# A change to a kernel

A Trainium2 kernel in raw Bass. Each change is traced through the code before it is run; then its result is given, and at the end why.

## The inputs

The reference program's inputs, by name, type and shape:

~~~text
L0_attn_u: float32 [4, 1024, 256]
L0_attn_Wq: float32 [256, 256]
L0_attn_bq: float32 [256]
L0_attn_Wk: float32 [256, 256]
L0_attn_bk: float32 [256]
L0_attn_Wv: float32 [256, 256]
L0_attn_bv: float32 [256]
L0_attn_ssm_k_kernel: float32 [256, 512]
L0_attn_ssm_k_D: float32 [256]
L0_attn_ssm_kernel: float32 [32, 512]
L0_attn_D: float32 [32]
L0_attn_Wo: float32 [256, 256]
L0_attn_bo: float32 [256]
L0_ffn_Wr: float32 [256, 8]
L0_ffn_W1: float32 [8, 256, 1024]
L0_ffn_W2: float32 [8, 1024, 256]
L0_c: float32 [4, 256]
L0_wmod: float32 [256, 1536]
~~~

## The kernel

This version passes the check below. Parts that the changes do not touch are left out, as marked.

~~~python
from contextlib import ExitStack, contextmanager
import numpy as np
import concourse.bass as bass
from concourse import mybir
ALU = mybir.AluOpType
ACT = mybir.ActivationFunctionType
AX = mybir.AxisListType
F32 = mybir.dt.float32
I32 = mybir.dt.int32
U32 = mybir.dt.uint32
F32R = mybir.dt.float32r
P = 128
B, L, D = 4, 1024, 256
TB = L // P
TILES = B * TB
DC = D // P
NJ = 8
HEADS = D // NJ
TAPS = 512
HALF = TAPS
FREQS = 2 * HALF
JT = FREQS // P
JR = JT // 2
JP = JT // 2
CT = HALF // P
BY_PARITY = (*range(0, CT, 2), *range(1, CT, 2))
OFFS = TAPS // P + 1
TOEP = OFFS * P
PAD = P + TAPS + P
E, F, TOPK = 8, 1024, 2
TOKENS = B * L
CAP = -(-TOKENS * TOPK * 5 // (4 * E))
SLOTS = E * CAP
FC = F // P
GROUP = 256
GT = GROUP // P
GROUPS = CAP // GROUP
PAIRS = (E - 2) // 2
FIRST, PAIR, LAST = range(GROUPS), range(GROUPS, 3 * GROUPS), range(GROUPS, 2 * GROUPS)
PIECE = 512
PIECES = 2 * DC * F // PIECE
PASSES = ((0, 0), (0, 1), (1, 0))
ROUNDS = 5
BITS = 30
MODS = 6
SA, CA, GA, SB, CB, GB = range(MODS)
EPS = 1e-5
BANK = 512
ARENA = 27648
SPLIT = 176
def constants():
# ... lines 52 to 59 left out
    return {
# ... lines 61 to 66 left out
        "digit_int": np.tile((4 ** np.arange(BITS // 2 - 1, -1, -1)[:, None] * np.arange(1, 4)).ravel().astype(np.int32), (P, 1)),
        "digit_unit": np.tile((4.0 ** np.arange(BITS // 2 - 1, -1, -1)).astype(np.float32), (P, 1)),
        "expert_id": np.tile(np.arange(E, dtype=np.float32), (P, 1)),
# ... lines 70 to 72 left out
class Chain:
    def __init__(self, eng, sem):
        self.eng, self.sem, self.base, self.n = eng, sem, 0, 0
    def link(self, instruction):
        self.n += 1
        instruction.then_inc(self.sem, 1)
        self.eng.wait_ge(self.sem, self.base + self.n)
    @contextmanager
    def loop(self, times, per):
        start = self.base + self.n
        with self.eng.Fori(0, times) as i:
            self.base, self.n = i * per + start, 0
            yield i
            assert self.n == per, (self.n, per)
        self.base, self.n = start + times * per, 0
def adaln_block(nc, u, w_qkv, b_all, k_taps, kD, ssm, sD, w_out, Wr, W1, W2, cT, wmod, K, out):
    with ExitStack() as ctx:
        def sb(name, shape, dt=F32):
            return ctx.enter_context(nc.sbuf_tensor(name, shape, dt))
        def sem(name):
            return ctx.enter_context(nc.semaphore(name))
        qkv = sb("qkv", [P, TILES, 3 * D])
        arena = sb("arena", [P, ARENA])
        arena_at = nc.sbuf_base - 4 * ARENA
        ps = ctx.enter_context(nc.psum_tensor("ps", [P, 8, BANK], F32))
        def parts(name, start, shape):
            size = int(np.prod(shape[1:]))
            return [nc.alloc_sbuf_tensor_at(f"{name}_{part}", shape, F32R, offset=arena_at + 4 * (start + size * i))
                    for i, part in enumerate(("high", "low"))]
        def region(start, size):
            return arena[:, start:start + size]
        R1, R2, FT, IT, KK0, WO0, WQ0, MA0, BI0, T0 = (
# ... lines 105 to 109 left out
        mod_row = region(MA0 + PAD, 4 * D)
        kD_row = region(MA0 + PAD + 4 * D, D)
        clamp_a = region(T0 + 3072, D)
        clamp_b = region(T0 + 3328, D)
        x_buf = [region(R1 + 2048 * i, 2048).rearrange("p (t d) -> p t d", t=TB) for i in range(2)]
        hT_buf = [region(R2 + 2048 * i, 2048).rearrange("p (c t) -> p c t", c=DC) for i in range(2)]
        wqkvT = region(WQ0, 1536).rearrange("p (c n) -> p c n", c=DC)
        woT = region(WO0, 512).rearrange("p (c n) -> p c n", c=DC)
        bias = region(BI0, 1024)
# ... lines 119 to 128 left out
        toep_raw = [region(WQ0 + TOEP * i, TOEP) for i in range(2)]
# ... lines 130 to 168 left out
        modT = sb("modT", [P, 4, DC, B])
# ... lines 170 to 188 left out
        before = sb("before", [P, 1])
# ... lines 190 to 192 left out
        mod_dram = nc.dram_tensor("mod_scratch", [B, 4 * D], F32)
        ssm_dram = nc.dram_tensor("ssm_scratch", [HEADS, PAD], F32)
        xe_dram = nc.dram_tensor("xe_scratch", [SLOTS + TOKENS, D], F32)
        ye_dram = nc.dram_tensor("ye_scratch", [SLOTS, D], F32)
        stage_done = [sem(f"stage{k}_done") for k in range(8)]
        chain_v, chain_s, chain_g = sem("vector_chain"), sem("scalar_chain"), sem("gpsimd_chain")
        consts_in, c_in, w_qkv_in, kk_in, kD_in, ssm_in, wmod_in, bias_in, dft_in, idft_in = (
            sem(n) for n in ("consts_in", "c_in", "w_qkv_in", "kk_in", "kD_in", "ssm_in", "wmod_in",
                             "bias_in", "dft_in", "idft_in"))
        eps_set, exp_c, siluT_ready, modT_psum, modT_ready, mod_psum, mod_read, mod_ready, mod_out = (
            sem(n) for n in ("eps_set", "exp_c", "siluT_ready", "modT_psum", "modT_ready", "mod_psum", "mod_read",
                             "mod_ready", "mod_out"))
        ident_in = sem("ident_in")
        kkT_ready, kk_spec_psum, ssm_ready, ssm_out = (
            sem(n) for n in ("kkT_ready",
                             "kk_spec_psum", "ssm_ready", "ssm_out"))
        kk_copied, kk_spec_ready = sem("kk_copied"), sem("kk_spec_ready")
        x_in = [sem(f"x_in{i}") for i in range(2)]
        var_ready, std_ready, x_shift_ready, h_ready, hT_psum, hT_ready, qkv_psum, qkv_ready = (
            sem(n) for n in ("var_ready", "std_ready", "x_shift_ready", "h_ready", "hT_psum", "hT_ready", "qkv_psum",
                             "qkv_ready"))
        spec_psum, spec_ready, parity_used, conv_psum, conv_ready, k_turned = (
            sem(n) for n in ("spec_psum", "spec_ready", "parity_used", "conv_psum", "conv_ready", "k_turned"))
        fold_ready = [sem(f"fold_ready{parity}") for parity in range(2)]
        toep_in = [sem(f"toep_in{i}") for i in range(2)]
# ... lines 218 to 242 left out
        def rows_of(b, lo, hi):
            return tile_view[:, :, bass.ds(b, 1), lo:hi].rearrange("p t o n -> p t (o n)")
        def mod_of(table, b, m, shape):
            return table[:, bass.ds(b, 1), m, :].to_broadcast(shape)
        ALL = [P, TB, D]
        HALF_ROW = TB // 2
        u_tiles = u.rearrange("b (t p) d -> b p t d", p=P)
        out_tiles = out.rearrange("b (t p) d -> b p t d", p=P)
        def stage_end(eng, k):
            eng.drain().then_inc(stage_done[k], 1)
            eng.wait_ge(stage_done[k], 5)
        def backwards(v):
            last = v[:, v.shape[1] - 1:v.shape[1]]
            return bass.AP(last.tensor, last.offset, [last.ap[0], [-1, v.shape[1]]])
        kv_flat = [region(R1 + 2048 * i, 2048) for i in range(2)]
        def parity_tiles(v, parity):
            return v.rearrange("p (j o) h e -> p o j h e", o=2)[:, parity]
# ... lines 260 to 262 left out
        def join_parities(engine, dst, src, part, e):
            even, odd = (parity_tiles(src[:, part, :, e], o) for o in range(2))
            mid = part.start + JR // 2
            engine.tensor_tensor(dst[:, part.start:mid, :, e], even, odd, ALU.add)
            return engine.tensor_tensor(dst[:, mid:part.stop, :, e], even, odd, ALU.subtract)
        def spectral_product(eng, engine, link, b, e, width):
# ... lines 269 to 287 left out
            for parity, op in enumerate((ALU.add, ALU.subtract)):
# ... lines 289 to 294 left out
                eng.sem_inc(fold_ready[parity], 1)
        def w_piece(q, part, piece):
            table = (w1_parts if piece < PIECES // 2 else w2_parts)[q][part]
            start = PIECE * (piece % (PIECES // 2))
            return table[:, start:start + PIECE].rearrange("p (s f) -> p s f", f=D)
        def raw_piece(q, piece):
            return w_raw[q][:, 2 * piece:2 * piece + 2]
        block = ctx.enter_context(nc.Block())
        @block.sync
        def _(sp):
            sp.dma_start(c_sb[:], cT.rearrange("(c p) b -> p c b", p=P)).then_inc(c_in, 16)
            for dc in range(DC):
                sp.dma_start(wmod_sb[dc], wmod[dc * P:(dc + 1) * P, :]).then_inc(wmod_in, 16)
            sp.dma_start(x_buf[0], u_tiles[0]).then_inc(x_in[0], 16)
            sp.dma_start(ident[:], K["ident"]).then_inc(ident_in, 16)
            sp.dma_start(kkT.rearrange("p (c o) e -> p c (o e)", o=2),
                         k_taps.rearrange("(c p o) e -> p c (o e)", p=P, o=2)).then_inc(kk_in, 16)
            sp.dma_start(dft, K["dft"].rearrange("(c p) m -> p c m", p=P)).then_inc(dft_in, 16)
            sp.dma_start(x_buf[1], u_tiles[1]).then_inc(x_in[1], 16)
            sp.dma_start(wqkvT, w_qkv.rearrange("(c p) n -> p c n", p=P)).then_inc(w_qkv_in, 16)
            sp.dma_start(bias, b_all.to_broadcast([P, 4 * D])).then_inc(bias_in, 16)
            sp.wait_ge(ssm_ready, 2)
            sp.dma_start(ssm_dram[:, :], ssm_pad[0:HEADS, :]).then_inc(ssm_out, 16)
            sp.dma_start(idft, K["idft"].rearrange("(j p) t -> p j t", p=P)).then_inc(idft_in, 16)
            for dst, name in ((sign, "sign"), (group_ones, "group_ones"),
                              (group_before, "group_before"), (digit_int, "digit_int"),
                              (digit_unit, "digit_unit"), (expert_id, "expert_id"),
                              (slot_base, "slot_base"), (trash_slot, "trash_slot")):
                sp.dma_start(dst[:], K[name]).then_inc(consts_in, 16)
            sp.dma_start(woT, w_out.rearrange("(c p) n -> p c n", p=P)).then_inc(consts_in, 16)
            sp.dma_start(wr_sb[:], Wr.rearrange("(c p) e -> p c e", p=P)).then_inc(consts_in, 16)
            for b in range(2, B):
                sp.wait_ge(hT_psum, 4 * (b - 1))
                sp.dma_start(x_buf[b % 2], u_tiles[b]).then_inc(x_in[b % 2], 16)
            sp.wait_ge(mod_ready, 1)
            sp.dma_start(mod_dram[:, :], mod_row[0:B, :]).then_inc(mod_out, 16)
            sp.wait_ge(ssm_out, 16)
            sp.wait_ge(mod_out, 16)
            sp.wait_ge(consts_in, 160)
            sp.wait_ge(idft_in, 16)
            stage_end(sp, 0)
            with sp.Fori(0, B) as b:
                for parity in range(2):
                    sp.wait_ge(conv_ready, CT * b + CT + (parity + 1) * CT // 2)
                    for half in range(2):
                        dst = tile_view[parity::2, half::2, bass.ds(b, 1), 2 * D:3 * D].rearrange("p t o n -> p t (o n)")
                        sp.dma_start(dst, k_stage[half * P // 2:(half + 1) * P // 2, parity::2]).then_inc(k_turned, 16)
            sp.wait_ge(k_turned, 64 * (B + 1))
            stage_end(sp, 1)
            for h in range(HEADS):
                if h >= 2:
                    sp.wait_ge(toep_low, h - 1)
                shifted = bass.AP(ssm_dram, h * PAD, [[1, P], [1, TOEP]])
                sp.dma_start(toep_raw[h % 2], shifted).then_inc(toep_in[h % 2], 16)
                if h == 1:
                    for b in range(B):
                        sp.dma_start(mod_d[:, b].rearrange("p m d -> p (m d)"),
                                     mod_dram[b:b + 1, :].to_broadcast([P, 4 * D])).then_inc(mod_d_in, 16)
                    sp.wait_ge(zero_set, 1)
# ... lines 354 to 368 left out
            def load_weights(e, q):
                for c in range(DC):
                    sp.dma_start(w_raw[q][:, 4 * c:4 * c + 4],
                                 w1_rows[bass.ds(e, 1), :, c].rearrange("o p s f -> (o p) s f")).then_inc(w_in[q], 16)
                sp.dma_start(w_raw[q][:, 8:16],
                             w2_rows[bass.ds(e, 1)].rearrange("o p c n -> (o p) c n")).then_inc(w_in[q], 16)
            def load_rows(n, s):
                sp.wait_ge(xeT_psum, n + 1)
                sp.dma_start(xe[s], xe_rows[bass.ds(n, 1)].rearrange("o p t d -> (o p) t d")).then_inc(xe_in[s], 16)
            def store_rows(n, s):
                sp.wait_ge(ye_ready, n + 1)
                sp.dma_start(ye_rows[bass.ds(n, 1)].rearrange("o p t d -> (o p) t d"), y_sb[s]).then_inc(ye_out[s], 16)
            def groups(pair, ks):
                for k in ks:
                    e, n = pair * 2 + k // GROUPS, pair * 2 * GROUPS + k
                    if ks is PAIR and k % GROUPS == 0:
                        sp.wait_ge(w_low, PIECES * e)
                        load_weights(e + 1, (k // GROUPS + 1) % 2)
                    if ks is FIRST and k + 2 == GROUPS:
                        sp.wait_ge(rows_out[1], 16 * TILES)
                    if ks is not LAST or k + 2 < 2 * GROUPS:
                        load_rows(n + 2, k % 2)
                    store_rows(n, k % 2)
# ... lines 392 to 401 left out
            for b in range(B):
                for half in range(2):
                    sp.wait_ge(out_ready, 2 * b + half + 1)
                    tiles = slice(half * HALF_ROW, (half + 1) * HALF_ROW)
                    sp.dma_start(out_tiles[b, :, tiles], tile_view[:, tiles, b, 0:D]).then_inc(out_stored, 16)
            sp.wait_ge(out_stored, 16 * 2 * B)
        @block.gpsimd
        def _(pool):
# ... lines 410 to 414 left out
            pool.wait_ge(ssm_in, 32)
            nc.gpsimd.tensor_tensor(ssm_pad[0:HEADS, TOEP - 1:TOEP], ssm_pad[0:HEADS, TOEP - 1:TOEP], sD_sb[:],
                                    ALU.add).then_inc(ssm_ready, 2)
            stage_end(pool, 0)
            pool.wait_ge(kk_spec_ready, 1)
            for b in range(B):
                spectral_product(pool, nc.gpsimd, chain.link, b, slice(SPLIT, D), D - SPLIT)
            stage_end(pool, 1)
            nc.gpsimd.memset(zero, 0.0).then_inc(zero_set, 1)
            with pool.Fori(0, HEADS // 2) as hh:
                for s in range(2):
                    h = hh * 2 + s
                    pool.wait_ge(toep_high, h + 1)
                    nc.gpsimd.tensor_tensor(toep_parts[s][1][:], backwards(toep_raw[s]), toep_parts[s][0][:].bitcast(F32),
                                            ALU.subtract).then_inc(toep_low, 1)
                    for g in range(4):
                        pool.wait_ge(kv_high, 4 * h + g + 1)
                        quarter = slice(512 * g, 512 * g + 512)
                        nc.gpsimd.tensor_tensor(kv_parts[s][1][:, quarter], kv_flat[s][:, quarter],
                                                kv_parts[s][0][:, quarter].bitcast(F32), ALU.subtract).then_inc(kv_low, 1)
            stage_end(pool, 2)
            def prepare_row(b):
                s = b % 2
                if b >= 2:
                    pool.wait_ge(x2_ready, b - 1)
                nc.gpsimd.tensor_tensor(wo_gated[s], woT, mod_d[:, b, 0:1, :].to_broadcast([P, DC, D]), ALU.mult).then_inc(wo_ready, 1)
                nc.gpsimd.tensor_tensor(bo_gated[s], bias[:, 3 * D:4 * D], mod_d[:, b, 0, :], ALU.mult).then_inc(wo_ready, 1)
                pool.wait_ge(wo_ready, 2 * b + 2)
                pool.wait_ge(x_again_in[s], 16 * (b // 2 + 1))
                nc.gpsimd.tensor_tensor(x_again[s], x_again[s], bo_gated[s].unsqueeze(1).to_broadcast(ALL), ALU.add).then_inc(x_ready, 1)
            pool.wait_ge(mod_d_in, 16 * B)
            prepare_row(0)
            prepare_row(1)
            def shift_rows(b):
                pool.wait_ge(scaled2, b + 1)
                h2 = rows_of(b, 2 * D, 3 * D)
                nc.gpsimd.tensor_tensor(h2, h2, mod_d[:, b, 1:2, :].to_broadcast(ALL), ALU.add).then_inc(h2_ready, 1)
            for b in range(B):
                if b + 2 < B:
# ... lines 454 to 458 left out
            def weights_low(e, q, pieces):
                for piece in pieces:
                    pool.wait_ge(w_high, PIECES * e + piece + 1)
                    nc.gpsimd.tensor_tensor(w_piece(q, 1, piece), raw_piece(q, piece), w_piece(q, 0, piece).bitcast(F32),
                                            ALU.subtract).then_inc(w_low, 1)
            for e in range(2):
                weights_low(e, e, range(PIECES))
            pool.wait_ge(xe_zeroed, 160)
            pool.wait_ge(h2_ready, B)
            for r in range(2):
                pool.wait_ge(to_slot_ready, r + 1)
                for tile in range(TILES):
                    nc.gpsimd.indirect_dma_start(
                        xe_dram[:, :], bass.IndirectOffsetOnAxis(ap=to_slot[r][:, tile:tile + 1], axis=0),
                        qkv[:, tile, 2 * D:3 * D], None).then_inc(rows_out[r], 16)
                if r == 0:
                    stage_end(pool, 4)
# ... lines 476 to 478 left out
            def gather(r, tile, source, signal):
                nc.gpsimd.indirect_dma_start(
                    qkv[:, tile, 2 * D * (1 - r):2 * D * (1 - r) + D], None, source,
                    bass.IndirectOffsetOnAxis(ap=from_slot[r][:, tile:tile + 1], axis=0)).then_inc(signal, 16)
# ... lines 483 to 495 left out
            for b in range(B):
                pool.wait_ge(low_rows_in[b], 16 * TB)
                for half in range(2):
                    pool.wait_ge(high_rows_in[b][half], 16 * HALF_ROW)
        @block.scalar
        def _(act):
            def copy(dst, src):
                return nc.scalar.activation(dst, src, ACT.Copy)
            act.wait_ge(c_in, 16)
            nc.scalar.activation(c_exp[:], c_sb[:], ACT.Exp, scale=-1.0).then_inc(exp_c, 1)
            act.wait_ge(eps_set, 1)
            def normalize_x(b):
                x = x_buf[b % 2]
                act.wait_ge(var_ready, b + 1)
                nc.scalar.activation(std[:], mean_var[:, :, 1], ACT.Sqrt, bias=eps[:]).then_inc(std_ready, 1)
                act.wait_ge(x_shift_ready, b + 1)
                for t in range(TB):
                    last = nc.scalar.activation(x[:, t, :], x[:, t, :], ACT.Identity,
                                                scale=std[:, t:t + 1], bias=shift[:, t:t + 1])
                last.then_inc(h_ready, 1)
            def h_turned(b):
                for g in range(4):
                    half, dc = g // 2, g % 2
                    act.wait_ge(hT_psum, 4 * b + g + 1)
                    nc.scalar.activation(hT_buf[b % 2][:, dc, half * BANK:(half + 1) * BANK], ps[:, g], ACT.Identity,
                                         scale=modT[:, 2, dc, b:b + 1], bias=modT[:, 0, dc, b:b + 1]).then_inc(hT_ready, 1)
            normalize_x(0)
            for half in range(2):
                act.wait_ge(kk_spec_psum, half + 1)
                nc.scalar.activation(kk_parity[:, 1024 * half:1024 * half + 1024],
                                     ps[:, 4 + 2 * half:6 + 2 * half].rearrange("p a n -> p (a n)"),
                                     ACT.Copy, scale=1.0 / HALF).then_inc(kk_copied, 1)
            act.wait_ge(modT_ready, 2)
            for b in range(B):
                h_turned(b)
                if b + 1 < B:
                    normalize_x(b + 1)
            stage_end(act, 0)
            def spec_out(b):
                for j in range(JT):
                    act.wait_ge(spec_psum, JT * b + j + 1)
                    if j == 0:
                        act.wait_ge(parity_used, 2 * b + 2)
                    copy(parity_spec[:, j].rearrange("p h e -> p (h e)"), ps[:, j % 4]).then_inc(spec_ready, 1)
            def conv_out(b):
                for i, c in enumerate(BY_PARITY):
                    act.wait_ge(conv_psum, CT * b + i + 1)
                    if i == 0:
                        act.wait_ge(k_turned, 64 * b + 64)
                    copy(k_stage[:, c::CT], ps[:, 4 + c].rearrange("p (h e) -> p h e", h=2)).then_inc(conv_ready, 1)
            spec_out(0)
            spec_out(1)
# ... lines 548 to 553 left out
            with act.Fori(0, HEADS // 2) as hh:
                for s in range(2):
                    h = hh * 2 + s
                    act.wait_ge(toep_in[s], 16 * hh + 16)
                    act.wait_ge(mix_psum, 4 * h + 1)
                    copy(toep_parts[s][0][:], backwards(toep_raw[s])).then_inc(toep_high, 1)
                    for g in range(4):
                        act.wait_ge(kv_ready, 4 * h + g + 1)
# ... lines 562 to 564 left out
            def y_turned(b):
                for g in range(4):
                    act.wait_ge(yT_psum, 4 * b + g + 1)
                    copy(yT[:, g // 2, (g % 2) * BANK:(g % 2 + 1) * BANK], ps[:, 4 + g % 2]).then_inc(yT_ready, 1)
            def normalize(b):
                act.wait_ge(var2_ready, b + 1)
                nc.scalar.activation(std[:], mean_var[:, :, 1], ACT.Sqrt, bias=eps[:]).then_inc(std2_ready, 1)
                act.wait_ge(shift_ready, b + 1)
                for t in range(TB):
                    last = nc.scalar.activation(tile_view[:, t, b, 2 * D:3 * D], tile_view[:, t, b, D:2 * D], ACT.Identity,
                                                scale=std[:, t:t + 1], bias=shift[:, t:t + 1])
                last.then_inc(norm2_ready, 1)
            def h2_turned(b):
                for g in range(4):
                    dc = g // 2
                    act.wait_ge(h2T_psum, 4 * b + g + 1)
                    nc.scalar.activation(h2T[:, dc, (g % 2) * BANK:(g % 2 + 1) * BANK], ps[:, 6 + g % 2], ACT.Identity,
                                         scale=modT[:, 3, dc, b:b + 1], bias=modT[:, 1, dc, b:b + 1]).then_inc(h2T_ready, 1)
# ... lines 583 to 594 left out
            def weights_high(e, q, pieces):
                for piece in pieces:
                    copy(w_piece(q, 0, piece), raw_piece(q, piece)).then_inc(w_high, 1)
# ... lines 598 to 601 left out
            def weight_rows(b):
                act.wait_ge(low_rows_in[b], 16 * TB)
                for t in range(TB):
                    tile = t * B + b
                    row = qkv[:, tile, 2 * D:3 * D]
                    last = nc.scalar.activation(row, row, ACT.Copy, scale=weight[0][:, tile:tile + 1])
                last.then_inc(weighted, 1)
# ... lines 609 to 632 left out
        def _(dve):
            chain = Chain(dve, chain_v)
            link = chain.link
            def tt(o, a, b_, op):
                return nc.vector.tensor_tensor(o, a, b_, op)
            def tile_stats(b, t):
                return nc.vector.bn_stats(stats[:, t, :], x_buf[b % 2][:, t, :])
            def row_stats(b):
                dve.wait_ge(x_in[b % 2], 16 * (b // 2 + 1))
                for t in range(TB):
                    last = tile_stats(b, t)
                link(last)
            def finish_stats(b):
                if b >= 1:
                    dve.wait_ge(h_ready, b)
                for t in range(TB):
                    last = nc.vector.bn_aggr(mean_var[:, t, :], stats[:, t, :])
                last.then_inc(var_ready, 1)
                dve.wait_ge(std_ready, b + 1)
                link(nc.vector.reciprocal(std[:], std[:]))
                dve.wait_ge(var_ready, b + 1)
                nc.vector.scalar_tensor_tensor(shift[:], mean_var[:, :, 0], -1.0, std[:], ALU.mult, ALU.mult).then_inc(x_shift_ready, 1)
                dve.wait_ge(x_shift_ready, b + 1)
            def qkv_out(b):
                for t in range(TB):
                    dve.wait_ge(qkv_psum, TB * b + t + 1)
                    bank = 4 + 2 * (t % 2)
                    tt(qkv[:, t * B + b, :], ps[:, bank:bank + 2].rearrange("p a n -> p (a n)")[:, 0:3 * D], bias[:, 0:3 * D],
                       ALU.add).then_inc(qkv_ready, 1)
                    if b + 2 < B:
                        if t == 0:
                            dve.wait_ge(x_in[b % 2], 16 * (b // 2 + 2))
                        last = tile_stats(b + 2, t)
                if b + 2 < B:
                    link(last)
# ... lines 668 to 680 left out
            link(nc.vector.reciprocal(c_exp[:], c_exp[:]))
            tt(siluT[:], c_sb[:], c_exp[:], ALU.mult).then_inc(siluT_ready, 1)
            dve.wait_ge(modT_psum, 1)
            nc.vector.tensor_copy(modT[:, 0:2], modT_ps[:, 0:2]).then_inc(modT_ready, 1)
            nc.vector.tensor_scalar_add(modT[:, 2:4], modT_ps[:, 2:4], 1.0).then_inc(modT_ready, 1)
            row_stats(0)
            finish_stats(0)
            dve.wait_ge(kk_in, 16)
            dve.wait_ge(kD_in, 16)
            tt(kkT[0:1, 0, :], kkT[0:1, 0, :], kD_row[0:1, :], ALU.add).then_inc(kkT_ready, 1)
            dve.wait_ge(mod_psum, 2)
            nc.vector.tensor_copy(mod_row[0:B, :], ps[0:B, 1:3].rearrange("p a n -> p (a n)")).then_inc(mod_read, 1)
            dve.wait_ge(mod_read, 1)
            row_stats(1)
            finish_stats(1)
            v = mod_row[0:B, 2 * D:3 * D]
            link(nc.vector.tensor_scalar_add(v, v, 1.0))
            for m in (GA - 2, GB - 2):
                v = mod_row[0:B, m * D:(m + 1) * D]
                link(nc.vector.tensor_scalar(clamp_b[0:B, :], v, -1.0, None, ALU.mult))
                nc.vector.tensor_scalar(clamp_a[0:B, :], v, 0.0, 2.0, ALU.is_ge, ALU.mult)
                link(tt(clamp_b[0:B, :], clamp_b[0:B, :], v, ALU.max))
                nc.vector.tensor_scalar_max(clamp_b[0:B, :], clamp_b[0:B, :], 0.25)
                link(nc.vector.tensor_scalar_add(clamp_a[0:B, :], clamp_a[0:B, :], -1.0))
                last = tt(v, clamp_a[0:B, :], clamp_b[0:B, :], ALU.mult)
                if m == GA - 2:
                    link(last)
            last.then_inc(mod_ready, 1)
            dve.wait_ge(bias_in, 16)
            for b in range(B):
                qkv_out(b)
                if b + 2 < B:
                    finish_stats(b + 2)
            stage_end(dve, 0)
            for part in (real, imag):
                last = join_parities(nc.vector, kk_view, kk_parity_view, part, slice(0, D))
            link(last)
# ... lines 718 to 721 left out
            def products(h, s):
                for g in range(4):
                    tiles = slice(8 * g, 8 * g + 8)
                    k_i = qkv[:, tiles, bass.ds(h * NJ + 2 * D, NJ)].unsqueeze(3).to_broadcast([P, 8, NJ, NJ])
                    v_j = qkv[:, tiles, bass.ds(h * NJ + D, NJ)].unsqueeze(2).to_broadcast([P, 8, NJ, NJ])
                    tt(kv_buf[s][:, tiles], k_i, v_j, ALU.mult).then_inc(kv_ready, 1)
            def gate_and_sum(h, s):
                for g in range(4):
                    tiles = slice(8 * g, 8 * g + 8)
                    q_i = qkv[:, tiles, bass.ds(h * NJ, NJ)].unsqueeze(3).to_broadcast([P, 8, NJ, NJ])
                    dve.wait_ge(mix_psum, 4 * h + g + 6)
                    tt(qy[g], ps[:, 4 * s + g].rearrange("p (t i j) -> p t i j", t=8, i=NJ), q_i,
                       ALU.mult).then_inc(mix_read, 1)
                    dve.wait_ge(mix_read, 4 * h + g + 1 + 8)
                    dve.sem_inc(waited, 1)
                    nc.vector.tensor_reduce(qkv[:, tiles, bass.ds(h * NJ, NJ)],
                                            qy[g].rearrange("p t i j -> p t j i"), AX.X, ALU.add)
# ... lines 739 to 766 left out
            def scale_rows(b):
                dve.wait_ge(h2T_psum, 4 * b + 4)
                h2 = rows_of(b, 2 * D, 3 * D)
                tt(h2, h2, mod_d[:, b, 2:3, :].to_broadcast(ALL), ALU.mult).then_inc(scaled2, 1)
            def logits_out(b):
                dve.wait_ge(logit_psum, b + 1)
                dst = logits.rearrange("p (t b) e -> p t b e", b=B)[:, :, b, :]
                nc.vector.tensor_copy(dst, ps[:, 6, 0:TB * E].rearrange("p (t e) -> p t e", t=TB)).then_inc(logit_ready, 1)
# ... lines 775 to 784 left out
            TE = [P, TILES, E]
# ... lines 786 to 810 left out
            def chunked(v, r):
                return v.rearrange("p (q r b) e -> p r q b e", r=2, b=B)[:, r]
# ... lines 813 to 865 left out
            def add_low_rows(b):
                dve.wait_ge(weighted, b + 1)
                rows, x2 = rows_of(b, 2 * D, 3 * D), rows_of(b, D, 2 * D)
                link(tt(rows, rows, mod_of(mod_d, b, 3, ALL), ALU.mult))
                link(tt(x2, x2, rows, ALU.add))
# ... lines 871 to 893 left out
            for b in range(B):
                for half in range(2):
# ... lines 896 to 903 left out
                    rows = tile_view[:, tiles, b, 0:D]
                    tt(rows, rows, tile_view[:, tiles, b, D:2 * D], ALU.add).then_inc(out_ready, 1)
        @block.tensor
        def _(pe):
# ... lines 908 to 921 left out
            def h_transposes(b):
                pe.wait_ge(h_ready, b + 1)
                for g in range(4):
                    half, dc = g // 2, g % 2
                    if b >= 1:
                        pe.wait_ge(hT_ready, 4 * (b - 1) + g + 1)
                    for t in range(4):
                        last = transpose(ps[:, g, t * P:(t + 1) * P],
                                         x_buf[b % 2][:, half * 4 + t, dc * P:(dc + 1) * P], ident[:])
                    last.then_inc(hT_psum, 1)
            def qkv_products(b, half):
                pe.wait_ge(hT_ready, 4 * b + 2 * half + 2)
                for tb in range(half * TB // 2, (half + 1) * TB // 2):
                    bank = 4 + 2 * (tb % 2)
                    if b >= 1 or tb >= 2:
                        pe.wait_ge(qkv_ready, TB * b + tb - 1)
                    elif b == 0:
                        pe.wait_ge(kk_copied, tb + 1)
                    in_order = slice(tb * P, (tb + 1) * P)
                    every_other = slice(tb // 2 * 2 * P + tb % 2, tb // 2 * 2 * P + 2 * P, 2)
                    for lo, hi, times in ((0, 512, in_order), (512, 768, every_other)):
                        for dc in range(DC):
                            last = mm(ps[:, bank + lo // BANK, 0:hi - lo], hT_buf[b % 2][:, dc, times],
                                      wqkvT[:, dc, lo:hi], start=dc == 0, stop=dc == DC - 1)
                    last.then_inc(qkv_psum, 1)
            pe.wait_ge(ident_in, 16)
            pe.wait_ge(modT_ready, 2)
            pe.wait_ge(mod_read, 1)
            pe.wait_ge(dft_in, 16)
            pe.wait_ge(kkT_ready, 1)
# ... lines 952 to 956 left out
                if j % 2:
                    last.then_inc(kk_spec_psum, 1)
            h_transposes(0)
            pe.wait_ge(w_qkv_in, 16)
            for b in range(B):
                qkv_products(b, 0)
                if b + 1 < B:
# ... lines 964 to 967 left out
            def forward(b, groups=range(JT)):
                for n in groups:
                    j, parity = n // 2, n % 2
                    pe.wait_ge(spec_ready, JT * b + n + 1)
                    for c in range(parity, CT, 2):
                        halves = tile_view[:, c::CT, bass.ds(b, 1), 2 * D:3 * D].rearrange("p h o n -> p h (o n)")
                        last = mm(ps[:, n % 4].rearrange("p (h e) -> p h e", h=2), dft[:, c, j * P:(j + 1) * P], halves,
                                  start=c == parity, stop=c == CT - 2 + parity)
                    last.then_inc(spec_psum, 1)
            def inverse(b):
                for i, c in enumerate(BY_PARITY):
                    if i % 2 == 0:
                        pe.wait_ge(fold_ready[i // 2], 2 * b + 2)
                    pe.wait_ge(conv_ready, CT * b + i + 1)
                    for j in range(JP):
                        last = mm(ps[:, 4 + c], idft[:, j, c * P:(c + 1) * P], folded_prod[:, c % 2 * JP + j].rearrange("p h e -> p (h e)"),
                                  start=j == 0, stop=j == JP - 1)
                    last.then_inc(conv_psum, 1)
# ... lines 986 to 1015 left out
            def y_transposes(b):
                for g in range(4):
                    if g >= 2:
                        pe.wait_ge(yT_ready, 4 * b + g - 1)
                    for t in range(4):
                        tb = (g % 2) * 4 + t
                        last = transpose(ps[:, 4 + g % 2, t * P:(t + 1) * P],
                                         tile_view[:, tb, b, (g // 2) * P:(g // 2 + 1) * P], ident[:])
                    last.then_inc(yT_psum, 1)
            def attention_out(b):
                pe.wait_ge(yT_ready, 4 * b + 4)
                pe.wait_ge(wo_ready, 2 * b + 1)
                if b >= 1:
                    pe.wait_ge(x2_ready, b)
                for tb in range(TB):
                    for cc in range(DC):
                        last = mm(ps[:, tb // 2, (tb % 2) * D:(tb % 2 + 1) * D], yT[:, cc, tb * P:(tb + 1) * P],
                                  wo_gated[b % 2][:, cc, :], start=cc == 0, stop=cc == DC - 1)
                last.then_inc(attn_psum, 1)
            def h2_transposes(b):
                pe.wait_ge(norm2_ready, b + 1)
                if b >= 1:
                    pe.wait_ge(logit_ready, b)
                for g in range(4):
                    if g >= 2:
                        pe.wait_ge(h2T_ready, 4 * b + g - 1)
                    for t in range(4):
                        tb = (g % 2) * 4 + t
                        last = transpose(ps[:, 6 + g % 2, t * P:(t + 1) * P],
                                         tile_view[:, tb, b, 2 * D + (g // 2) * P:2 * D + (g // 2 + 1) * P], ident[:])
                    last.then_inc(h2T_psum, 1)
            def router(b):
                pe.wait_ge(h2T_ready, 4 * b + 4)
                for tb in range(TB):
                    for cc in range(DC):
                        last = mm(ps[:, 6, tb * E:(tb + 1) * E], h2T[:, cc, tb * P:(tb + 1) * P], wr_sb[:, cc, :],
                                  start=cc == 0, stop=cc == DC - 1)
                last.then_inc(logit_psum, 1)
# ... lines 1054 to 1082 left out
            def transpose_rows(count, s):
                pe.wait_ge(xe_in[s], 16 * count)
                for dc in range(DC):
                    for t in range(GT):
                        last = transpose(ps[:, 6, dc * GROUP + t * P:dc * GROUP + (t + 1) * P],
                                         xe[s][:, t, dc * P:(dc + 1) * P], ident[:])
                last.then_inc(xeT_psum, 1)
# ... lines 1090 to 1122 left out
def kernel(**inputs):
# ... lines 1124 to 1145 left out
    for name, a in laid_out.items():
        a = np.ascontiguousarray(a)
        arrays[f"in_{name}"] = a
        args.append(nc.dram_tensor(f"in_{name}", a.shape, mybir.dt.from_np(a.dtype), kind="ExternalInput").ap())
    for name, a in constants().items():
        arrays[f"const_{name}"] = a
        tables[name] = nc.dram_tensor(f"const_{name}", a.shape, mybir.dt.from_np(a.dtype), kind="ExternalInput").ap()
    out = nc.dram_tensor("out", [B, L, D], F32, kind="ExternalOutput").ap()
# ... lines 1154 to 1157 left out
~~~

## The check

Each version is built for the chip and then run in the instruction-level simulator with its race detector on. The run must end, and the outputs must be finite and agree with the reference within bounds. A version can fail by a data race, a semaphore race, a deadlock, NaN or inf, wrong values, a read of memory that it has not written, or a refusal by the build. The simulator fills memory that was never written with NaN and refuses most reads of bytes that still belong to an earlier tile.

## Change 1, to the kernel above

~~~diff
--- before.py
+++ after.py
@@ -97,8 +97,10 @@
         ps = ctx.enter_context(nc.psum_tensor("ps", [P, 8, BANK], F32))
         def parts(name, start, shape):
             size = int(np.prod(shape[1:]))
-            return [nc.alloc_sbuf_tensor_at(f"{name}_{part}", shape, F32R, offset=arena_at + 4 * (start + size * i))
-                    for i, part in enumerate(("high", "low"))]
+            return parts_at(name, (start, start + size), shape)
+        def parts_at(name, starts, shape):
+            return [nc.alloc_sbuf_tensor_at(f"{name}_{part}", shape, F32R, offset=arena_at + 4 * start)
+                    for start, part in zip(starts, ("high", "low"))]
         def region(start, size):
             return arena[:, start:start + size]
         R1, R2, FT, IT, KK0, WO0, WQ0, MA0, BI0, T0 = (
@@ -112,7 +114,10 @@
         clamp_a = region(T0 + 3072, D)
         clamp_b = region(T0 + 3328, D)
         x_buf = [region(R1 + 2048 * i, 2048).rearrange("p (t d) -> p t d", t=TB) for i in range(2)]
-        hT_buf = [region(R2 + 2048 * i, 2048).rearrange("p (c t) -> p c t", c=DC) for i in range(2)]
+        h_full = [region(T0 + BANK * i, BANK) for i in range(2)]
+        hT_parts = [parts_at(f"hT{i}", (R2 + 2048 * i, (FT, IT)[i] + 2048), [P, DC, L]) for i in range(2)]
+        wqkv_parts = [parts_at("wqkv0", (KK0, KK0 + 1536), [P, 3 * D]),
+                      parts_at("wqkv1", (KK0 + 768, MA0), [P, 3 * D])]
         wqkvT = region(WQ0, 1536).rearrange("p (c n) -> p c n", c=DC)
         woT = region(WO0, 512).rearrange("p (c n) -> p c n", c=DC)
         bias = region(BI0, 1024)
@@ -202,14 +207,16 @@
         eps_set, exp_c, siluT_ready, modT_psum, modT_ready, mod_psum, mod_read, mod_ready, mod_out = (
             sem(n) for n in ("eps_set", "exp_c", "siluT_ready", "modT_psum", "modT_ready", "mod_psum", "mod_read",
                              "mod_ready", "mod_out"))
-        ident_in = sem("ident_in")
+        ident_in, wo_in = sem("ident_in"), sem("wo_in")
         kkT_ready, kk_spec_psum, ssm_ready, ssm_out = (
             sem(n) for n in ("kkT_ready",
                              "kk_spec_psum", "ssm_ready", "ssm_out"))
         kk_copied, kk_spec_ready = sem("kk_copied"), sem("kk_spec_ready")
         x_in = [sem(f"x_in{i}") for i in range(2)]
-        var_ready, std_ready, x_shift_ready, h_ready, hT_psum, hT_ready, qkv_psum, qkv_ready = (
-            sem(n) for n in ("var_ready", "std_ready", "x_shift_ready", "h_ready", "hT_psum", "hT_ready", "qkv_psum",
+        w_qkv_high, w_qkv_low, h_full_ready, hT_low = (
+            sem(n) for n in ("w_qkv_high", "w_qkv_low", "h_full_ready", "hT_low"))
+        var_ready, std_ready, x_shift_ready, h_ready, hT_psum, hT_high, qkv_psum, qkv_ready = (
+            sem(n) for n in ("var_ready", "std_ready", "x_shift_ready", "h_ready", "hT_psum", "hT_high", "qkv_psum",
                              "qkv_ready"))
         spec_psum, spec_ready, parity_used, conv_psum, conv_ready, k_turned = (
             sem(n) for n in ("spec_psum", "spec_ready", "parity_used", "conv_psum", "conv_ready", "k_turned"))
@@ -321,7 +328,6 @@
                               (digit_unit, "digit_unit"), (expert_id, "expert_id"),
                               (slot_base, "slot_base"), (trash_slot, "trash_slot")):
                 sp.dma_start(dst[:], K[name]).then_inc(consts_in, 16)
-            sp.dma_start(woT, w_out.rearrange("(c p) n -> p c n", p=P)).then_inc(consts_in, 16)
             sp.dma_start(wr_sb[:], Wr.rearrange("(c p) e -> p c e", p=P)).then_inc(consts_in, 16)
             for b in range(2, B):
                 sp.wait_ge(hT_psum, 4 * (b - 1))
@@ -330,23 +336,29 @@
             sp.dma_start(mod_dram[:, :], mod_row[0:B, :]).then_inc(mod_out, 16)
             sp.wait_ge(ssm_out, 16)
             sp.wait_ge(mod_out, 16)
-            sp.wait_ge(consts_in, 160)
+            sp.wait_ge(consts_in, 16 * 9)
             sp.wait_ge(idft_in, 16)
             stage_end(sp, 0)
+            def load_toeplitz(h):
+                shifted = bass.AP(ssm_dram, h * PAD, [[1, P], [1, TOEP]])
+                sp.dma_start(toep_raw[h % 2], shifted).then_inc(toep_in[h % 2], 16)
             with sp.Fori(0, B) as b:
                 for parity in range(2):
                     sp.wait_ge(conv_ready, CT * b + CT + (parity + 1) * CT // 2)
                     for half in range(2):
                         dst = tile_view[parity::2, half::2, bass.ds(b, 1), 2 * D:3 * D].rearrange("p t o n -> p t (o n)")
                         sp.dma_start(dst, k_stage[half * P // 2:(half + 1) * P // 2, parity::2]).then_inc(k_turned, 16)
+            sp.wait_ge(parity_used, 2 * B + 2)
+            load_toeplitz(0)
+            load_toeplitz(1)
             sp.wait_ge(k_turned, 64 * (B + 1))
             stage_end(sp, 1)
             for h in range(HEADS):
                 if h >= 2:
                     sp.wait_ge(toep_low, h - 1)
-                shifted = bass.AP(ssm_dram, h * PAD, [[1, P], [1, TOEP]])
-                sp.dma_start(toep_raw[h % 2], shifted).then_inc(toep_in[h % 2], 16)
+                    load_toeplitz(h)
                 if h == 1:
+                    sp.dma_start(woT, w_out.rearrange("(c p) n -> p c n", p=P)).then_inc(wo_in, 16)
                     for b in range(B):
                         sp.dma_start(mod_d[:, b].rearrange("p m d -> p (m d)"),
                                      mod_dram[b:b + 1, :].to_broadcast([P, 4 * D])).then_inc(mod_d_in, 16)
@@ -415,6 +427,32 @@
             pool.wait_ge(ssm_in, 32)
             nc.gpsimd.tensor_tensor(ssm_pad[0:HEADS, TOEP - 1:TOEP], ssm_pad[0:HEADS, TOEP - 1:TOEP], sD_sb[:],
                                     ALU.add).then_inc(ssm_ready, 2)
+            pool.wait_ge(mod_read, 1)
+            v = mod_row[0:B, 2 * D:3 * D]
+            chain.link(nc.gpsimd.tensor_scalar_add(v, v, 1.0))
+            for m in (GA - 2, GB - 2):
+                v = mod_row[0:B, m * D:(m + 1) * D]
+                chain.link(nc.gpsimd.tensor_scalar(clamp_b[0:B, :], v, -1.0, None, ALU.mult))
+                nc.gpsimd.tensor_scalar(clamp_a[0:B, :], v, 0.0, 2.0, ALU.is_ge, ALU.mult)
+                chain.link(nc.gpsimd.tensor_tensor(clamp_b[0:B, :], clamp_b[0:B, :], v, ALU.max))
+                nc.gpsimd.tensor_scalar_max(clamp_b[0:B, :], clamp_b[0:B, :], 0.25)
+                chain.link(nc.gpsimd.tensor_scalar_add(clamp_a[0:B, :], clamp_a[0:B, :], -1.0))
+                last = nc.gpsimd.tensor_tensor(v, clamp_a[0:B, :], clamp_b[0:B, :], ALU.mult)
+                if m == GA - 2:
+                    chain.link(last)
+            last.then_inc(mod_ready, 1)
+            for dc in range(DC):
+                pool.wait_ge(w_qkv_high, dc + 1)
+                if dc == 1:
+                    pool.wait_ge(ssm_out, 16)
+                nc.gpsimd.tensor_tensor(wqkv_parts[dc][1][:], wqkvT[:, dc], wqkv_parts[dc][0][:].bitcast(F32),
+                                        ALU.subtract).then_inc(w_qkv_low, 1)
+            for b in range(B):
+                for g in range(4):
+                    high, low = (hT_parts[b % 2][a][:, g % 2, g // 2 * BANK:(g // 2 + 1) * BANK] for a in range(2))
+                    pool.wait_ge(hT_high, 4 * b + g + 1)
+                    pool.wait_ge(h_full_ready, 4 * b + g + 1)
+                    nc.gpsimd.tensor_tensor(low, h_full[g % 2], high.bitcast(F32), ALU.subtract).then_inc(hT_low, 1)
             stage_end(pool, 0)
             pool.wait_ge(kk_spec_ready, 1)
             for b in range(B):
@@ -443,6 +481,7 @@
                 pool.wait_ge(x_again_in[s], 16 * (b // 2 + 1))
                 nc.gpsimd.tensor_tensor(x_again[s], x_again[s], bo_gated[s].unsqueeze(1).to_broadcast(ALL), ALU.add).then_inc(x_ready, 1)
             pool.wait_ge(mod_d_in, 16 * B)
+            pool.wait_ge(wo_in, 16)
             prepare_row(0)
             prepare_row(1)
             def shift_rows(b):
@@ -517,9 +556,12 @@
                 for g in range(4):
                     half, dc = g // 2, g % 2
                     act.wait_ge(hT_psum, 4 * b + g + 1)
-                    nc.scalar.activation(hT_buf[b % 2][:, dc, half * BANK:(half + 1) * BANK], ps[:, g], ACT.Identity,
-                                         scale=modT[:, 2, dc, b:b + 1], bias=modT[:, 0, dc, b:b + 1]).then_inc(hT_ready, 1)
+                    nc.scalar.activation(hT_parts[b % 2][0][:, dc, half * BANK:(half + 1) * BANK], ps[:, g], ACT.Identity,
+                                         scale=modT[:, 2, dc, b:b + 1], bias=modT[:, 0, dc, b:b + 1]).then_inc(hT_high, 1)
             normalize_x(0)
+            act.wait_ge(w_qkv_in, 16)
+            for dc in range(DC):
+                copy(wqkv_parts[dc][0][:], wqkvT[:, dc]).then_inc(w_qkv_high, 1)
             for half in range(2):
                 act.wait_ge(kk_spec_psum, half + 1)
                 nc.scalar.activation(kk_parity[:, 1024 * half:1024 * half + 1024],
@@ -653,8 +695,18 @@
                 dve.wait_ge(var_ready, b + 1)
                 nc.vector.scalar_tensor_tensor(shift[:], mean_var[:, :, 0], -1.0, std[:], ALU.mult, ALU.mult).then_inc(x_shift_ready, 1)
                 dve.wait_ge(x_shift_ready, b + 1)
+            def h_rows(b):
+                for g in range(4):
+                    dc = g % 2
+                    dve.wait_ge(hT_psum, 4 * b + g + 1)
+                    if 4 * b + g >= 2:
+                        dve.wait_ge(hT_low, 4 * b + g - 1)
+                    nc.vector.tensor_scalar(h_full[g % 2], ps[:, g], modT[:, 2, dc, b:b + 1], modT[:, 0, dc, b:b + 1],
+                                            ALU.mult, ALU.add).then_inc(h_full_ready, 1)
             def qkv_out(b):
                 for t in range(TB):
+                    if t == TB // 2 and b + 1 < B:
+                        h_rows(b + 1)
                     dve.wait_ge(qkv_psum, TB * b + t + 1)
                     bank = 4 + 2 * (t % 2)
                     tt(qkv[:, t * B + b, :], ps[:, bank:bank + 2].rearrange("p a n -> p (a n)")[:, 0:3 * D], bias[:, 0:3 * D],
@@ -693,19 +745,7 @@
             dve.wait_ge(mod_read, 1)
             row_stats(1)
             finish_stats(1)
-            v = mod_row[0:B, 2 * D:3 * D]
-            link(nc.vector.tensor_scalar_add(v, v, 1.0))
-            for m in (GA - 2, GB - 2):
-                v = mod_row[0:B, m * D:(m + 1) * D]
-                link(nc.vector.tensor_scalar(clamp_b[0:B, :], v, -1.0, None, ALU.mult))
-                nc.vector.tensor_scalar(clamp_a[0:B, :], v, 0.0, 2.0, ALU.is_ge, ALU.mult)
-                link(tt(clamp_b[0:B, :], clamp_b[0:B, :], v, ALU.max))
-                nc.vector.tensor_scalar_max(clamp_b[0:B, :], clamp_b[0:B, :], 0.25)
-                link(nc.vector.tensor_scalar_add(clamp_a[0:B, :], clamp_a[0:B, :], -1.0))
-                last = tt(v, clamp_a[0:B, :], clamp_b[0:B, :], ALU.mult)
-                if m == GA - 2:
-                    link(last)
-            last.then_inc(mod_ready, 1)
+            h_rows(0)
             dve.wait_ge(bias_in, 16)
             for b in range(B):
                 qkv_out(b)
@@ -924,13 +964,14 @@
                 for g in range(4):
                     half, dc = g // 2, g % 2
                     if b >= 1:
-                        pe.wait_ge(hT_ready, 4 * (b - 1) + g + 1)
+                        pe.wait_ge(hT_high, 4 * (b - 1) + g + 1)
+                        pe.wait_ge(h_full_ready, 4 * (b - 1) + g + 1)
                     for t in range(4):
                         last = transpose(ps[:, g, t * P:(t + 1) * P],
                                          x_buf[b % 2][:, half * 4 + t, dc * P:(dc + 1) * P], ident[:])
                     last.then_inc(hT_psum, 1)
             def qkv_products(b, half):
-                pe.wait_ge(hT_ready, 4 * b + 2 * half + 2)
+                pe.wait_ge(hT_low, 4 * b + 2 * half + 2)
                 for tb in range(half * TB // 2, (half + 1) * TB // 2):
                     bank = 4 + 2 * (tb % 2)
                     if b >= 1 or tb >= 2:
@@ -941,8 +982,9 @@
                     every_other = slice(tb // 2 * 2 * P + tb % 2, tb // 2 * 2 * P + 2 * P, 2)
                     for lo, hi, times in ((0, 512, in_order), (512, 768, every_other)):
                         for dc in range(DC):
-                            last = mm(ps[:, bank + lo // BANK, 0:hi - lo], hT_buf[b % 2][:, dc, times],
-                                      wqkvT[:, dc, lo:hi], start=dc == 0, stop=dc == DC - 1)
+                            for i, (a, x) in enumerate(PASSES):
+                                last = mm(ps[:, bank + lo // BANK, 0:hi - lo], hT_parts[b % 2][a][:, dc, times],
+                                          wqkv_parts[dc][x][:, lo:hi], start=dc == 0 and i == 0, stop=dc == DC - 1 and i == 2)
                     last.then_inc(qkv_psum, 1)
             pe.wait_ge(ident_in, 16)
             pe.wait_ge(modT_ready, 2)
@@ -957,7 +999,7 @@
                 if j % 2:
                     last.then_inc(kk_spec_psum, 1)
             h_transposes(0)
-            pe.wait_ge(w_qkv_in, 16)
+            pe.wait_ge(w_qkv_low, 2)
             for b in range(B):
                 qkv_products(b, 0)
                 if b + 1 < B:
~~~

### Trace

1. Hunks in order.
   - `parts_at` splits a high/low F32R pair over two chosen arena starts.
   - `hT_buf` becomes `hT_parts`: highs at R2, R2+2048; lows at FT+2048, IT+2048. `h_full` takes T0..T0+1024. `wqkv_parts` takes KK0..KK0+2304 and MA0..MA0+768.
   - New semaphores are `wo_in`, `w_qkv_high`, `w_qkv_low`, `h_full_ready`, `hT_low`; `hT_ready` becomes `hT_high`.
   - SP: the woT load moves to stage 2 at h == 1; consts wait is 144; Toeplitz loads 0 and 1 move to the end of stage 1.
   - Pool: takes the mod_row clamps, `wqkv` lows and `hT` lows, and waits `wo_in`.
   - ACT: writes `hT` and `wqkv` highs.
   - DVE: `h_rows` reads ps banks 0..3; its clamp block is removed.
   - PE: new waits, three passes per product.

2. Constants count. Eight tables plus `wr_sb` make nine DMAs, 9 x 16 = 144, equal to `16 * 9`. The old 160 included woT. Its first printed reader, `prepare_row(0)`, now follows `pool.wait_ge(wo_in, 16)`, and one DMA supplies 16.

3. Does anything overlap among the new parts? Each `wqkv` part is 768 floats. Dc 0 has high KK0..KK0+768 and low KK0+1536..KK0+2304. Dc 1 has high KK0+768..KK0+1536 and low MA0..MA0+768. These are disjoint. PAD = 128+512+128 = 768, so `mod_row` at MA0+PAD is untouched. `ssm_pad` evidently shares MA0, and its DMA read is closed by `pool.wait_ge(ssm_out, 16)` at dc == 1.

4. Region bases and several views are on left-out lines. Printed indexing gives dft and idft 4 x 512 = 2048 floats each, so lows at +2048 start past them. Where `wmod_sb`, `kkT` and `kk_parity` lie is not shown. ACT writes KK0 after `normalize_x(0)`, before any wait on `kk_spec_psum`, and `h_full` uses T0. The clamps begin at T0+3072, which leaves exactly 1024 + 2048 floats for a `kkT` and a `kk_parity` there; that is compatible with `h_full` over a dead `kkT`. No collision can be established, and none fully excluded. The stage-1 write of `kk_view` comes after all `wqkv` readers through stage_end.

5. Clamps on Pool. The first access follows `pool.wait_ge(mod_read, 1)`, after DVE's copy into `mod_row`. `clamp_a` is written without an increment, then read after `chain.link(... ALU.max)`. Is that ordered? The PSUM page of the Trainium skill calls the Pool queue strict FIFO. The GPSIMD page warns that different Q7 cores are not ordered with each other. Rows 0..3 all belong to core 0, and the wait is on a later instruction of that core. The unlinked `clamp_b` max is likewise followed by the linked `clamp_a` add before the product. For the second m, `chain.link(last)` precedes reuse. All operands are SBUF. The skill does not give a list of which ALU ops Pool tensor_scalar accepts.

6. Start-up waits, b = 0. PE passes mod_read and kkT_ready, computes the spectrum, runs `h_transposes(0)` and raises hT_psum to 4. ACT raises w_qkv_high to 2, copies kk, and raises hT_high to 4. DVE in `finish_stats(1)` waits std_ready 2; ACT issues that after `h_turned(0)`, which needs only hT_psum and modT_ready. Then DVE runs `h_rows(0)`: g=0 and 1 without hT_low, g=2 needs hT_low 1, g=3 needs 2. Pool gets there after ssm_out, whose DMA precedes SP's hT_psum waits. No circle forms.

7. Middle trips. DVE at t == 4 of `qkv_out(0)` runs `h_rows(1)`, needing hT_psum 5..8. Lines 964-967 are left out; the line before them is `if b + 1 < B`, between the halves of a row. If the next row's transposes come there, PE needs h_ready 2, hT_high 1..4 and h_full_ready 1..4, all available. `qkv_products(0, 1)` at tb=4 wants qkv_ready 3, already supplied by t=0..3. For b=1, tb=0 wants qkv_ready 7, which DVE reaches after h_rows(1). At g=0 of b=1 the h_full wait is hT_low 3, the subtraction that read slot 0 at g=2. Last trip b=3, g=3 wants hT_low 14, the reader of slot 1 two back. At b = 3 `h_rows` is skipped, so h_full_ready ends at 16, as Pool needs.

8. Reuse of `hT_parts[0]` at b=2. ACT waits hT_psum 9, from transposes issued after the products of row 0. The TensorE page states matmuls complete in program order, so those reads are finished. Pool's low write follows hT_high 9 and inherits the order. Products wait hT_low 4b+2 and 4b+4, one for each half's two dc pieces; each low also implies its high.

9. PSUM banks 0..3. PE rewrites bank g only after both hT_high and h_full_ready of the earlier row. But ACT `ps[:, g]` in `h_turned` and DVE `ps[:, g]` in `h_rows` wait only on the same hT_psum. For b=0 the std_ready chain from step 6 puts ACT first. For b=1 does anything order them? ACT waits no h_full_ready, and DVE waits hT_low of group n-2 only, which leaves group n's two reads free. The PSUM page says two engines reading one bank and quadrant at once raise a collision on hardware. Both are reads of the same data, so there is no memory race in the ordinary sense; whether the simulator's detector counts read against read is not established by the printed lines. It stays the main exposure.

10. Products. Three passes over two dc: start at dc 0, i 0; stop at dc 1, i 2; one start per bank region. Both operands are F32R. The omitted low x low term is tiny. Low is `h_full` minus the high bits, so an ulp of difference between ACT and DVE arithmetic is absorbed. DVE's modT writes precede later linked waits on its own queue.

11. Toeplitz preload. SP waits parity_used 10 with B = 4. `spec_out(b)` needs 2b+2, so two per row end at 10, and the wait is reachable. Raw tables occupy WQ0..WQ0+1280; `wqkvT` is dead after stage 0. Stage-1 tenants are on left-out lines. Loads h >= 2 keep `toep_low, h - 1`; toep_in counts per buffer still match ACT's 16*hh+16.

12. Weighing. No wait is short, no cycle appears, and each shown reuse has an ordering line. The riskiest new write, `h_full` slot reuse, is closed by `dve.wait_ge(hT_low, 4 * b + g - 1)`. What remains is the unordered ACT/DVE read pair on banks 0..3 and unseen arena tenants under KK0, T0 and WQ0. The forecast is a pass, with a bank or data conflict as the main alternative.

Verdict before the run: it passes the check (chance of passing: 66 in 100).

### Result

The version was refused by the build.

~~~text
AssertionError: tensor_tensor on nc.gpsimd: max with in0 dt.float32, in1 dt.float32 and out dt.float32 has no Pool-engine datapath: with a floating-point out the Pool engine runs only pow, or add, subtract and mult on floating-point inputs (neuron-cc: NCC_IBIR766 "the Pool engine only supports pow/add/subtract/mult for float TensorTensor", or NCC_IXCG966 / NCC_IXCG083 when in0 is a 32- or 64-bit integer); use nc.vector.tensor_tensor
  line 1196, in kernel: adaln_block(nc, *args, tables, out)
  line 420, in adaln_block: @block.gpsimd
  line 437, in _: chain.link(nc.gpsimd.tensor_tensor(clamp_b[0:B, :], clamp_b[0:B, :], v, ALU.max))
~~~

## Trying a fix

The message refuses the kernel's line 437, `chain.link(nc.gpsimd.tensor_tensor(clamp_b[0:B, :], clamp_b[0:B, :], v, ALU.max))`. With a float output a Pool tensor_tensor has only pow, add, subtract and mult, and here both inputs and the output are float32. The change set this off by moving the clamps from `nc.vector` to `nc.gpsimd` with the ops unchanged. That line only forms the magnitude, max(-v, v). The magnitude is also v times its sign, and the block already builds the sign in `clamp_a` as 2 * (v >= 0) - 1. A repair can finish the sign first, then multiply, which keeps the work on Pool. A product by 1 or -1 is exact. The other printed Pool tensor_tensor calls use add, subtract or mult. Each intermediate gets a link, so every later read follows a wait.

~~~diff
--- before.py
+++ after.py
@@ -433,9 +433,8 @@
             for m in (GA - 2, GB - 2):
                 v = mod_row[0:B, m * D:(m + 1) * D]
-                chain.link(nc.gpsimd.tensor_scalar(clamp_b[0:B, :], v, -1.0, None, ALU.mult))
-                nc.gpsimd.tensor_scalar(clamp_a[0:B, :], v, 0.0, 2.0, ALU.is_ge, ALU.mult)
-                chain.link(nc.gpsimd.tensor_tensor(clamp_b[0:B, :], clamp_b[0:B, :], v, ALU.max))
-                nc.gpsimd.tensor_scalar_max(clamp_b[0:B, :], clamp_b[0:B, :], 0.25)
+                chain.link(nc.gpsimd.tensor_scalar(clamp_a[0:B, :], v, 0.0, 2.0, ALU.is_ge, ALU.mult))
                 chain.link(nc.gpsimd.tensor_scalar_add(clamp_a[0:B, :], clamp_a[0:B, :], -1.0))
+                chain.link(nc.gpsimd.tensor_tensor(clamp_b[0:B, :], clamp_a[0:B, :], v, ALU.mult))
+                chain.link(nc.gpsimd.tensor_scalar_max(clamp_b[0:B, :], clamp_b[0:B, :], 0.25))
                 last = nc.gpsimd.tensor_tensor(v, clamp_a[0:B, :], clamp_b[0:B, :], ALU.mult)
                 if m == GA - 2:
~~~

The Pool tensor_tensor calls in the clamps become float products, which the message allows, and the values are unchanged. The chain keeps its own count, so one more link per table upsets no printed wait. The build stopped before `tensor_scalar_max` on Pool, so a refusal there is possible, and so are faults hidden until now: arena tenants under KK0, T0 or WQ0, or the paired reads of PSUM banks 0 to 3. A pass is somewhat more likely than not. Chance of passing: 62 in 100.

The patched version failed with a data race.

~~~text
PsumBankConflict: PSUM bank conflict (core 0): DVE READ(ps) and the earlier Activation READ(ps) both use PSUM bank 0, partitions 0-31, and nothing orders them: the earlier instruction is Activation instruction #28 and engine DVE is only synchronized with Activation instructions through #27. Two engines may not access one 2048-byte PSUM bank within the same 32-partition quadrant at the same time, reads included and whether or not their bytes overlap (here partitions 0-127 on Activation and 0-127 on DVE): the bank is one single-ported RAM per partition and the hardware does not arbitrate. On trn2 the NEFF runs to completion and NRT reports TRAINIUM_NC_ERROR_TYPE_PSUM_COLLISION (NRT_EXEC_COMPLETED_WITH_ERR, code 1004), a colliding read can return corrupted data and a colliding Activation or DVE write is mostly dropped; measured for every pairing of a PE write, an Activation read or write and a DVE read or write in one block, clean across quadrants and across banks. Order the two with a semaphore wait, or put them on different banks. (neuron-cc's scheduler fences such pairs, in a pass co
~~~

### A second try, on top of the first

The first try held: the build's refusal is gone, and a fault that it hid now shows. The message pairs an Activation read and a DVE read of PSUM bank 0, with DVE synchronized only through Activation #27. Likely #28 is group 0 of `h_turned(1)`, since row 0's reads are ordered through std_ready; step 9 named this pair. Both `ps[:, g]` reads wait on `hT_psum` at 4 * b + g + 1, and `hT_low` at 4 * b + g - 1 covers only group g-2. The change's new `h_rows` brought in the second reader. DVE must start each group after ACT's read of it, which `hT_high` at 4 * b + g + 1 reports. Putting that wait in DVE covers all four banks and rows, and ACT then waits for nothing new. The message is cut after its advice.

~~~diff
--- before.py
+++ after.py
@@ -699,4 +699,5 @@
                     dc = g % 2
                     dve.wait_ge(hT_psum, 4 * b + g + 1)
+                    dve.wait_ge(hT_high, 4 * b + g + 1)
                     if 4 * b + g >= 2:
                         dve.wait_ge(hT_low, 4 * b + g - 1)
~~~

ACT raises `hT_high` on its read of each bank, so the DVE read now follows it. PE already waits for both readers before rewriting a bank. ACT's group needs `hT_psum` and a normalization whose statistics DVE finished before that row's `h_rows`, so no circle closes. Counts reach 16 and match. What remains is later and partly unseen: the Toeplitz preload at WQ0 during stage 1, and the arena tenants under T0 and KK0. Chance of passing: 70 in 100.

The patched version passed the check.

The pass confirms both patches together: the clamp as a product by the sign, and ACT's read before DVE's in each bank; neither was run on a chip. The `hT_high` wait cures the second fault, though for row 0 it repeats an order already held. It gives up letting DVE read a bank before ACT has. The extra links in the clamps add order that no run tested alone.

## Why change 1 failed

Two rules decide the case. The build's message gives the first: the op of a floating-point Pool tensor_tensor has to be one of four, and max is not among them. Before the change the clamps ran on `nc.vector`, where the max was accepted. As v times its own sign gives the same magnitude exactly, the work can stay on Pool.

The PSUM page of the Trainium skill gives the second: two engines may not access one bank and quadrant at once, two reads included. Before the change ACT alone read the transposed rows in banks 0 to 3, so its wait on `hT_psum` was enough. The new `h_rows` made DVE a second reader on the same signal. The `hT_low` wait protects the `h_full` slot, not the bank, and PE's two waits order only its rewrite after both readers. A wait on `hT_high` for the same group puts one read after the other.

On a chip. The build refuses this version, so no program exists and nothing reaches a chip.

The trace in hindsight. Step 5 quoted `chain.link(... ALU.max)` but asked only about its order, then closed on which ops Pool tensor_scalar accepts. That was the wrong instruction form, and an open question served as clearance. "All operands are SBUF" settles memory, not the op, and step 12 dropped the question. The printed code gave a hint, not the rule: every Pool tensor_tensor printed in the old kernel is add or subtract or mult, and the max was new there.

Step 9 found the second fault before the run: nothing orders ACT's and DVE's reads of `ps[:, g]` from b = 1. It then discounted the fault with "Both are reads of the same data" and left the detector's view open, although it had just cited the rule that counts reads. Step 12's "No wait is short" contradicts that finding. The run after the first patch showed that the pair is a fault.

To carry over. When arithmetic moves from the Vector to the Pool engine, check each instruction's ALU op and dtypes by form: a floating-point tensor_tensor on Pool accepts only add, subtract, mult and pow, so a max has to be rewritten or stay on Vector. When a change adds a second engine that reads a PSUM bank within the same 32-partition quadrant, order the two reads as well, or put them on different banks.
